# Modulated transformer block: causal grouped-query attention and gated MLP

A Trainium2 kernel in raw Bass, and a series of changes to it. Each change is traced through the code, then its result is given.

The kernel runs one transformer block over 2 sequences of 1024 tokens: modulated layer norms, causal grouped-query attention, and a gated MLP whose weights are rebuilt through Hadamard butterflies. Each engine has its own program in one `block`, and hand-placed semaphores order the engines; `this(s, t, k)` turns a count within a turn into an absolute value. Attention runs as 2 × 4 turns of `b` and `g`, in which the PE and the DVE step through the same list `WALK`. Most matmul operands are split into high and low float32r parts, and PSUM is four two-bank tensors named as `S`, `T` and `X`. The SBUF tensor `prob` holds probabilities in the loops and start-up data such as `wmod_sb` before them.

## The inputs

The reference program's inputs, by name, type and shape:

~~~text
L0_attn_x: float32 [2, 1024, 256]
L0_attn_weight_qkv: float32 [3072, 256]
L0_attn_weight_proj: float32 [256, 2048]
L0_ffn_SU_ug: float32 [256]
L0_ffn_SU_dp: float32 [1024]
L0_ffn_Wscale_ug: float32 [2048]
L0_ffn_Wscale_dp: float32 [256]
L0_ffn_W_up: float32 [1024, 256]
L0_ffn_W_gate: float32 [1024, 256]
L0_ffn_W_down: float32 [256, 1024]
L0_c: float32 [2, 256]
L0_wmod: float32 [256, 1536]
~~~

## The kernel

This version passes the check below. Parts that the changes do not touch are left out, as marked.

~~~python
import numpy as np
import concourse.bass as bass
from concourse import mybir
from contextlib import ExitStack
F32 = mybir.dt.float32
F32R = mybir.dt.float32r
BF16 = mybir.dt.bfloat16
ALU = mybir.AluOpType
ACT = mybir.ActivationFunctionType
AX = mybir.AxisListType
P = 128
B, SEQ, HID = 2, 1024, 256
NKV, QPG, D = 4, 4, 128
INTER = 1024
KH = HID // P
NT = SEQ // P
NM = INTER // P
CH = 512
CT = CH // P
NC_B = SEQ // CH
LP = 2
NP = NT // LP
GW = (QPG + 2) * D
SCALE = float(D) ** -0.5
EPS = 1e-5
MASKED = -1e30
STEPS = [NT - 1 - s for s in range(NT)]
UNITS = [(i, j) for i in STEPS for j in range(i + 1)]
NU = len(UNITS)
LAST = {i: max(n for n, u in enumerate(UNITS) if u[0] == i) for i in STEPS}
SA, CA, GA, SB, CB, GB = range(6)
SCORES_AT = {7: (0, 2, 6, 8), 6: (0, 2, 4, 7), 5: (0, 4, 4, 8), 4: (0, 0, 0, 1), 3: (0, 0, 0, 3), 2: (0, 0, 0, 1), 1: (0, 0, 0, 0)}
PROJECT_AT = 1
KEEP = 1
def walk():
    out = [("C", 0, 0), ("C", 1, 0), ("C", 2, 0), ("C", 3, 0), ("VT", 0, 0), ("C", 4, 0), ("C", 5, 0), ("L", 0, 0)]
    for h in range(QPG):
        out += [("S", STEPS[0], h), ("C", 6 + h, 0)]
    out += [("C", 10, 0), ("S", STEPS[1], 0), ("C", 11, 0)]
    lag = 2
    def values(n):
        out.append(("V", n, 0))
        i, j = UNITS[n]
        if i < STEPS[0] and j == min(PROJECT_AT, i):
            out.append(("Y", i + 1, 0))
    for n, (i, j) in enumerate(UNITS[:-1]):
        out += [("S", i - 1, h) for h in range(QPG) if (n or h) and SCORES_AT[i][h] == 2 * j]
        out.append(("T", n, 0))
        out += [("S", i - 1, h) for h in range(QPG) if (n or h) and SCORES_AT[i][h] == 2 * j + 1]
        if n >= lag:
            values(n - lag)
    out += [("V", NU - 3, 0), ("V", NU - 2, 0), ("T", NU - 1, 0), ("Y", 2, 0), ("V", NU - 1, 0), ("Y", 1, 0), ("Y", 0, 0)]
    return out
WALK = walk()
PIECES = [0, 1, 4, 5, 2, 3]
FIRST = [("P", 0), ("P", 1), ("G", 0), ("P", 2), ("G", 1), ("D", 0), ("P", 3), ("G", 2), ("D", 1), ("P", 4), ("G", 3),
         ("D", 2), ("P", 5), ("G", 4), ("D", 3), ("L", 0), ("G", 5), ("D", 4), ("L", 1), ("G", 6), ("D", 5), ("L", 2),
         ("G", 7), ("L", 3), ("D", 6)]
def halves(i):
    n = (i + 1) * P
    return (2, n // 2) if n > CH else (1, n)
def build(nc, x_in, wqkv, wproj, wmod, c_cols, wug, wdn, su_ug, su_dp, ws_ug, ws_dp, ident_in, mask_in, had_in, out):
    ctx = ExitStack()
    with ctx:
        def sb(name, shape, dt=F32):
            return ctx.enter_context(nc.sbuf_tensor(name, shape, dt))
        def sem(name):
            return ctx.enter_context(nc.semaphore(name))
# ... lines 69 to 83 left out
        w_hi = sb("w_hi", [P, KH, GW], F32R)
        w_lo = sb("w_lo", [P, KH, GW], F32R)
        wp_raw = sb("wp_raw", [P, QPG, HID])
        wp_hi = sb("wp_hi", [P, QPG, HID], F32R)
        wp_lo = sb("wp_lo", [P, QPG, HID], F32R)
        raw_down = sb("raw_down", [P, NM * HID])
        sum_dn, dif_dn = (sb(name, [P, 2, KH, HID])[:, :, :, :] for name in ("sum_down", "dif_down"))
        had_r = [sb(f"had_r{n}", [P, 2 * P], F32R)[:, :] for n in range(2)]
        ga_row = sb("ga_row", [P, B, HID])
        cols = sb("cols", [P, 6, KH, B])
        ident = sb("ident", [P, P])
        ident_b = sb("ident_b", [P, P], BF16)
        mask_b = sb("mask_b", [P, P], BF16)
        nmax = sb("nmax", [P, 2, QPG])
        rsum = sb("rsum", [P, 2, QPG])
        rinv = sb("rinv", [P, 2, QPG])
        xhat0 = sb("xhat", [P, LP, HID])
        h320 = sb("h32", [P, KH, LP * P])
        stats = sb("stats", [P, 2, LP, 6])
# ... lines 103 to 112 left out
        flat = prob[:, :, :, :].rearrange("p a h n -> p (a h n)")
        def part(start, *shape):
            size = int(np.prod(shape))
            names = "abcd"[:len(shape)]
            return flat[:, start:start + size].rearrange(
                f"p ({' '.join(names)}) -> p {' '.join(names)}", **dict(zip(names, shape)))
        vt = prob[:, 1, 0, :]
        xhat = [xhat0, part(0, LP, HID)]
        h32 = [h320, part(512, KH, LP * P)]
        wmod_sb = part(1024, KH, 6 * HID)
        mask_f = part(5120, 1, P)
        guard_a, guard_b = part(5248, B, HID), part(5760, B, HID)
        had_f = part(6272, 2, 2 * P)
        raw = [prob[:, n // 2, n % 2 * 2:n % 2 * 2 + 2, CH:2 * CH] for n in range(4)]
        raw += [raw_down[:, n * KH * CH:(n + 1) * KH * CH].rearrange("p (k n) -> p k n", k=KH) for n in range(2)]
        raw_dn = raw_down[:, :].rearrange("p (a k o n) -> p a k o n", a=2, k=KH, o=2)
        g32, silu, yt = (prob[:, n // 2, n % 2 * 2:n % 2 * 2 + 2, 0:CH] for n in range(3))
        o_out = prob[:, 1, 2, :].rearrange("p (t n) -> p t n", t=CT)
        raw_hi = [w_hi[:, :, 0:CH], o_hi[:, :, :]]
        raw_lo = [w_lo[:, :, 0:CH], o_lo[:, :, :]]
        wu_hi = q_hi[:, :, :].rearrange("p (k b) n -> p k (b n)", k=KH)
        wu_lo = q_lo[:, :, :].rearrange("p (k b) n -> p k (b n)", k=KH)
        wd_hi = [a[:, :].rearrange("p (m n) -> p m n", m=4) for a in (k_hi, k_lo)]
        wd_lo = [a[:, :, :].rearrange("p m d -> p (m d)").rearrange("p (m n) -> p m n", m=4) for a in (v_hi, v_lo)]
        g_hi, g_lo = pt_hi, pt_lo
        psum = [ctx.enter_context(nc.psum_tensor(f"ps{n}", [P, 2 * CH], F32)) for n in range(4)]
        S = [psum[0], psum[1]]
        T = [psum[2][:, 0:CH], psum[2][:, CH:2 * CH]]
        X = [psum[3][:, 0:CH], psum[3][:, CH:2 * CH]]
        O = [X[s % 2] for s in range(NT - 1)] + [psum[1][:, CH:2 * CH]]
# ... lines 143 to 153 left out
        pool_self = sem("pool_self")
        dve_gate, act_gate, pool_gate = sem("dve_gate"), sem("act_gate"), sem("pool_gate")
        ln = [{k: sem(f"ln{r}_{k}") for k in ("stats", "aggr", "vare", "rstd", "xhat", "tr", "h32", "hi", "lo")} for r in range(3)]
        LN_SLOTS = [2, 1, 1]
        qkv_done, qkv_hi, qkv_lo = sem("qkv_done"), sem("qkv_hi"), sem("qkv_lo")
        vt_done, vtr_done, v_hi_s, v_lo_s = sem("vt_done"), sem("vtr_done"), sem("v_hi_done"), sem("v_lo_done")
        s_done, max_done, exp_done = sem("scores_done"), sem("max_done"), sem("exp_done")
        rinv_done, prob_done = sem("rinv_done"), sem("prob_done")
        t_done, pth_done, ptl_done = sem("transposed"), sem("pt_hi_done"), sem("pt_lo_done")
        pv_done, oh_done, ol_done = sem("pv_done"), sem("o_hi_done"), sem("o_lo_done")
        y_done, add_done = sem("y_done"), sem("x_added")
        w_ready, wp_ready = sem("w_ready"), sem("wp_ready")
        raw_s = [sem(f"raw_loaded{n}") for n in range(5)]
        had_s, fly_s = sem("had_loaded"), sem("butterflies")
        rhi_s, rlo_s, fmm_s, fhi_s, wf_ok = (sem("raw_hi_done"), sem("raw_lo_done"), sem("hadamard_done"),
                                             sem("wf_hi"), sem("wf_ready"))
        rlo0_s, rhi1_s = sem("raw_lo_first_done"), sem("raw_hi_second_done")
        gu_s, silu_s, g32_s, ghi_s, g_ok = sem("gate_up_done"), sem("silu_done"), sem("g32_done"), sem("g_hi_done"), sem("g_ready")
        dn_s, yt_s, ytr_s, fin_s, out_s = sem("down_done"), sem("yt_done"), sem("y_transposed"), sem("out_ready"), sem("out_stored")
        PER_PE = {qkv_done: 12, vtr_done: 2, s_done: 32, t_done: NU, pv_done: NU, y_done: NT}
        PER_ACT = {qkv_hi: 10, vt_done: 2, v_hi_s: 2, exp_done: 32, pth_done: NU, oh_done: NT}
        PER_DVE = {qkv_lo: 10, v_lo_s: 2, max_done: 32, rinv_done: 32, ptl_done: NU, ol_done: NT, add_done: NT}
        PER_POOL = {prob_done: 32}
        per = {s.name: n for d in (PER_PE, PER_ACT, PER_DVE, PER_POOL) for s, n in d.items()}
        TURNS = B * NKV
        def this(s, t, k):
            return (t + 1) * per[s.name] + k
        CHUNKS = [("v", 0, 0), ("v", 0, 1), ("k", 0, 0), ("k", 0, 1)]
        CHUNKS += [("q", h, 1) for h in range(QPG)] + [("q", h, 0) for h in range(QPG)]
        def bank(c):
            return psum[c // 2][:, c % 2 * CH:(c % 2 + 1) * CH] if c < 4 else X[c % 2]
        def score_banks(i, h):
            at = 0 if halves(i)[0] == 2 else h // 2 * CH
            return S[h % 2][:, at:at + halves(i)[0] * CH]
        def ln_step(r, b, g, slot):
            if r == 1:
                return b * NKV + g, b * -NT + g * LP + NT, b * -1 + 1, b
            n = g * LN_SLOTS[r] + slot
            return n, r // 2 * NT + n * LP, r // 2, r // 2
        W = [X if n == 1 else T for n in range(len(PIECES))]
        def ln_bank(r, g, slot):
            return T[g % 2] if r == 2 else T[slot]
        block = ctx.enter_context(nc.Block())
        @block.sync
        def _(sp):
            sp.sem_inc(out_s, 16)
            def load_x(c):
                sp.dma_start(x[:, c * CT:(c + 1) * CT, :],
                             x_in[c * CT:(c + 1) * CT, :, :].rearrange("t p n -> p t n")).then_inc(x_in_s[min(c, NC_B)], 16)
            def load_wmod(n):
                part_n = slice((0, 2, 6)[n] * HID, (0, 2, 6)[n + 1] * HID)
                sp.dma_start(wmod_sb[:, :, part_n], wmod[:, part_n].rearrange("(k p) n -> p k n", p=P)).then_inc(wmod_s[n], 16)
            sp.dma_start(sc[:, 0, :, :], c_cols).then_inc(c_s, 16)
            load_x(0)
            load_wmod(0)
            load_x(1)
            load_wmod(1)
            sp.dma_start(w_raw[:, :, :], wqkv[0, :, :].rearrange("p (k n) -> p k n", k=KH)).then_inc(wraw_s, 16)
            load_x(2)
            load_x(3)
            sp.dma_start(had_f, had_in.rearrange("p (a n) -> p a n", a=2)).then_inc(had_s, 16)
            sp.dma_start(raw_down[:, :], wdn).then_inc(raw_s[4], 16)
            with sp.Fori(0, B) as b:
                with sp.Fori(0, NKV) as g:
                    t = b * NKV + g
                    sp.wait_ge(wp_ready, t + 1)
                    sp.dma_start(wp_raw[:, :, :],
                                 wproj[bass.ds(g, 1), :, :].rearrange("a p (h n) -> p (a h) n", h=QPG)).then_inc(wpraw_s, 16)
                    sp.wait_ge(w_ready, t + 1)
                    sp.dma_start(w_raw[:, :, :],
                                 wqkv[bass.ds(g + 1, 1), :, :].rearrange("a p (k n) -> p (a k) n", k=KH)).then_inc(wraw_s, 16)
            wide = sum(i + 1 for i in STEPS if i >= CT)
            sp.wait_ge(t_done, this(t_done, TURNS - 1, wide))
            for n in range(4):
                sp.dma_start(raw[n], wug[n, :, :].rearrange("p (k n) -> p k n", k=KH)).then_inc(raw_s[n], 16)
            with sp.Fori(0, B * NC_B) as c:
                sp.wait_ge(fin_s, (c + 2) * 2)
                sp.dma_start(out[bass.ds(c * CT, CT), :, :].rearrange("t p n -> p t n"), o_out).then_inc(out_s, 16)
            sp.wait_ge(out_s, 16 * (B * NC_B + 1))
        @block.gpsimd
        def _(pool):
            g_ = nc.gpsimd
            pool.sem_inc(prob_done, per["prob_done"])
            pool.sem_inc(wp_ready, 1)
            g_.memset(mhalf[:, :], -0.5).then_inc(pool_self, 1)
            link = [1]
            def ln_rstd(r, b, g, slot):
                n = ln_step(r, b, g, slot)[0]
                pool.wait_ge(ln[r]["vare"], n + 1)
                g_.tensor_tensor(rstd[:, slot, :], vare[:, slot, :], mhalf[:, :], ALU.pow).then_inc(ln[r]["rstd"], 1)
            def ln_low(r, b, g, slot):
                n, block, _, _ = ln_step(r, b, g, slot)
                pool.wait_ge(ln[r]["hi"], n + LN_SLOTS[r] + 1)
                at = bass.ds(block * P, LP * P)
                g_.tensor_tensor(h_lo[:, :, at], h32[slot][:, :, :], h_hi[:, :, at].bitcast(F32), ALU.subtract).then_inc(ln[r]["lo"], 1)
            def split_w():
                g_.tensor_scalar(w_hi[:, :, :], w_raw[:, :, :], 1.0, 1.0, ALU.mult, ALU.mult).then_inc(pool_self, 1)
            for r, slots in enumerate(LN_SLOTS):
                pool.sem_inc(ln[r]["lo"], slots)
            pool.wait_ge(pool_self, 1)
            for slot in range(2):
                ln_rstd(0, 0, 0, slot)
            for slot in range(2):
                ln_rstd(0, 0, 1, slot)
            pool.wait_ge(wraw_s, 16)
            split_w()
            for g in range(NP // 2):
                for slot in range(2):
                    ln_low(0, 0, g, slot)
            pool.wait_ge(raw_s[4], 16)
            a = raw_dn
            g_.tensor_tensor(sum_dn, a[:, :, :, 0, :], a[:, :, :, 1, :], ALU.add)
            g_.tensor_tensor(dif_dn, a[:, :, :, 0, :], a[:, :, :, 1, :], ALU.subtract).then_inc(fly_s, 1)
            pool.wait_ge(gate_ok, 1)
            with pool.Fori(0, B) as b:
                with pool.Fori(0, NKV) as g:
                    t = b * NKV + g
                    ln_rstd(1, b, g, 0)
                    pool.wait_ge(wpraw_s, (t + 1) * 16)
                    g_.tensor_tensor(wp_raw[:, :, :], wp_raw[:, :, :],
                                     ga_row[:, bass.ds(b, 1), :].to_broadcast([P, QPG, HID]), ALU.mult).then_inc(pool_self, 1)
                    pool.wait_ge(y_done, this(y_done, t, 0))
                    pool.wait_ge(pool_self, t * 3 + 3)
                    pool.sem_inc(pool_gate, 1)
                    g_.tensor_scalar(wp_hi[:, :, :], wp_raw[:, :, :], 1.0, 1.0, ALU.mult, ALU.mult).then_inc(pool_self, 1)
                    pool.wait_ge(pool_self, t * 3 + 4)
                    g_.tensor_tensor(wp_lo[:, :, :], wp_raw[:, :, :], wp_hi[:, :, :].bitcast(F32), ALU.subtract).then_inc(wp_ready, 1)
                    ln_low(1, b, g, 0)
                    for s, i in enumerate(STEPS):
                        for h in range(QPG):
                            e = QPG * s + h
                            pool.wait_ge(rinv_done, this(rinv_done, t, e + 1))
                            pool.sem_inc(pool_gate, 1)
                            row = prob[:, s % 2, h, 0:(i + 1) * P]
                            g_.tensor_scalar(row, row, rinv[:, s % 2, h:h + 1], 1.0, ALU.mult, ALU.mult).then_inc(prob_done, 1)
                        if s == 1:
                            pool.wait_ge(wraw_s, (t + 2) * 16)
                            pool.wait_ge(qkv_done, this(qkv_done, t, 12))
                            pool.sem_inc(pool_gate, 1)
                            split_w()
                            pool.wait_ge(pool_self, t * 3 + 5)
                            g_.tensor_tensor(w_lo[:, :, :], w_raw[:, :, :], w_hi[:, :, :].bitcast(F32),
                                             ALU.subtract).then_inc(w_ready, 1)
            def raw_high(n):
                if n >= 2:
                    pool.wait_ge(fmm_s, (n - 1) * KH)
                g_.tensor_scalar(raw_hi[n % 2], raw[PIECES[n]], 1.0, 1.0, ALU.mult, ALU.mult).then_inc(rhi_s, 1)
            pool.wait_ge(raw_s[0], 16)
            raw_high(0)
            pool.wait_ge(rhi_s, 1)
            g_.tensor_tensor(raw_lo[0], raw[0], raw_hi[0].bitcast(F32), ALU.subtract).then_inc(rlo0_s, 1)
            pool.wait_ge(fly_s, 1)
            for one, z in enumerate((sum_dn, dif_dn)):
                g_.tensor_tensor(a[:, 0, :, one, :], z[:, 0, :, :], z[:, 1, :, :], ALU.add)
                last = g_.tensor_tensor(a[:, 1, :, one, :], z[:, 0, :, :], z[:, 1, :, :], ALU.subtract)
            last.then_inc(fly_s, 1)
            pool.wait_ge(fly_s, 2)
            for n in range(2, len(PIECES)):
                if PIECES[n] < 4:
                    pool.wait_ge(raw_s[PIECES[n]], 16)
                raw_high(n)
            ln_rstd(2, 0, 0, 0)
            for n in range(NP):
# ... lines 317 to 320 left out
        def _(act):
# ... lines 322 to 325 left out
            for r, slots in enumerate(LN_SLOTS):
                act.sem_inc(ln[r]["h32"], slots)
                act.sem_inc(ln[r]["hi"], slots)
            act.dma_start(ident[:, :], ident_in).then_inc(ident_s, 16)
            act.wait_ge(c_s, 16)
            a_.activation(sc[:, 1, :, :], sc[:, 0, :, :], ACT.Exp, scale=-1.0).then_inc(silu_e, 1)
            act.dma_start(mask_f[:, 0, :], mask_in).then_inc(small_s, 16)
            act.dma_start(su_u[:, :], su_ug).then_inc(small_s, 16)
            act.dma_start(su_d[:, :], su_dp).then_inc(small_s, 16)
            act.dma_start(ws_u[:, :], ws_ug).then_inc(small_s, 16)
            act.dma_start(ws_d[:, :], ws_dp).then_inc(small_s, 16)
            def ln_modulate(r, b, g, slot):
                n, block, batch, which = ln_step(r, b, g, slot)
# ... lines 339 to 344 left out
                for k in range(KH):
                    for to in (h32[slot][:, k, :], h_hi[:, k, at])[:2 if r == 1 else 1]:
                        last = a_.activation(to, ln_bank(r, g, slot)[:, k * LP * P:(k + 1) * LP * P], ACT.Identity,
                                             scale=cols[:, bass.ds(gain, 1), k, bass.ds(batch, 1)].rearrange("p a b -> p (a b)"),
                                             bias=cols[:, bass.ds(shift, 1), k, bass.ds(batch, 1)].rearrange("p a b -> p (a b)"))
                last.then_inc(ln[r]["hi" if r == 1 else "h32"], 1)
            act.wait_ge(mod_ok, 1)
            for g in range(NP // 2):
                for slot in range(2):
                    ln_modulate(0, 0, g, slot)
            act.wait_ge(small_s, 5 * 16)
            with act.Fori(0, B) as b:
                with act.Fori(0, NKV) as g:
                    t = b * NKV + g
                    def v_high():
                        for n in range(2):
                            act.wait_ge(vtr_done, this(vtr_done, t, n + 1))
                            a_.activation(v_hi[:, 4 * n:4 * n + 4, :].rearrange("p j d -> p (j d)"), T[n],
                                          ACT.Copy).then_inc(v_hi_s, 1)
                    def chunk(c):
                        what, h, half = CHUNKS[c]
                        act.wait_ge(qkv_done, this(qkv_done, t, c + 1))
                        span = slice(half * CH, (half + 1) * CH)
                        if what == "v":
                            a_.activation(vt[:, span], bank(c), ACT.Copy).then_inc(vt_done, 1)
                        elif what == "k":
                            a_.activation(k_hi[:, span], bank(c), ACT.Copy).then_inc(qkv_hi, 1)
                        else:
                            a_.activation(q_hi[:, h, span], bank(c), ACT.Copy, scale=SCALE).then_inc(qkv_hi, 1)
                    waiting = []
                    def exps():
                        while waiting:
                            i, h = waiting.pop(0)
                            s = NT - 1 - i
                            nb, w = halves(i)
                            act.wait_ge(max_done, this(max_done, t, QPG * s + h + 1))
                            a_.activation(prob[:, s % 2, h, 0:nb * w].rearrange("p (a n) -> p a n", a=nb),
                                          score_banks(i, h).rearrange("p (a n) -> p a n", a=nb)[:, :, 0:w],
                                          ACT.Exp, bias=nmax[:, s % 2, h:h + 1],
                                          accum_out=rsum[:, s % 2, h:h + 1]).then_inc(exp_done, 1)
# ... lines 385 to 420 left out
            def gate(c, m):
                act.wait_ge(g32_s, c * NM + m + 1)
                act.wait_ge(gu_s, c * NM + m + 1)
                a_.activation(silu[:, m % 2, :], S[m % 2][:, 0:CH], ACT.Silu,
                              scale=ws_u[:, NM + m:NM + m + 1]).then_inc(silu_s, 1)
            def down_out(c):
                act.wait_ge(ytr_s, c * KH + KH)
                for k in range(KH):
                    act.wait_ge(dn_s, c * KH + k + 1)
                    act.sem_inc(act_gate, 1)
                    a_.activation(yt[:, k, :], X[k], ACT.Identity,
                                  scale=cols[:, GB, k, bass.ds(c // NC_B, 1)]).then_inc(yt_s, 1)
# ... lines 433 to 446 left out
        def _(dve):
# ... lines 448 to 453 left out
            def link(ins):
                count[0] += 1
                ins.then_inc(dve_self, 1)
                dve.wait_ge(dve_self, count[0])
# ... lines 458 to 462 left out
            def guard(dst, tmp1, tmp2):
                link(v_.scalar_tensor_tensor(tmp1, dst, -1.0, dst, ALU.mult, ALU.max))
                link(v_.tensor_scalar(tmp1, tmp1, 0.25, None, ALU.max))
                link(v_.tensor_scalar(tmp2, dst, 0.0, 2.0, ALU.is_ge, ALU.mult))
                return v_.scalar_tensor_tensor(dst, tmp2, -1.0, tmp1, ALU.add, ALU.mult)
            def ln_front(r, b, g, slot):
                s = ln[r]
                n, block, _, _ = ln_step(r, b, g, slot)
                for j in range(LP):
                    last = v_.bn_stats(stats[:, slot, j, :], x[:, bass.ds(block + j, 1), :].rearrange("p a n -> p (a n)"))
                last.then_inc(s["stats"], 1)
                dve.wait_ge(s["stats"], n + 1)
                dve.sem_inc(dve_gate, 1)
                for j in range(LP):
                    last = v_.bn_aggr(mv[:, slot, j, :], stats[:, slot, j, :])
                last.then_inc(s["aggr"], 1)
                dve.wait_ge(s["aggr"], n + 1)
                v_.tensor_scalar(vare[:, slot, :], mv[:, slot, :, 1], EPS, None, ALU.add).then_inc(s["vare"], 1)
            def ln_normalise(r, b, g, slot):
                s = ln[r]
                n, block, _, _ = ln_step(r, b, g, slot)
                dve.wait_ge(s["tr"], n + 1)
                dve.wait_ge(s["rstd"], n + 1)
                for j in range(LP):
                    last = v_.tensor_scalar(xhat[slot][:, j, :], x[:, bass.ds(block + j, 1), :].rearrange("p a n -> p (a n)"),
                                            mv[:, slot, j, 0:1], rstd[:, slot, j:j + 1], ALU.subtract, ALU.mult)
                last.then_inc(s["xhat"], 1)
            def ln_high(r, b, g, slot):
                n, block, _, _ = ln_step(r, b, g, slot)
                dve.wait_ge(ln[r]["h32"], n + LN_SLOTS[r] + 1)
                v_.tensor_copy(h_hi[:, :, block * P:(block + LP) * P], h32[slot][:, :, :]).then_inc(ln[r]["hi"], 1)
            dve.wait_ge(x_in_s[0], 16)
            for slot in range(2):
                ln_front(0, 0, 0, slot)
            for slot in range(2):
                ln_normalise(0, 0, 0, slot)
            dve.wait_ge(x_in_s[1], 16)
            for slot in range(2):
                ln_front(0, 0, 1, slot)
            dve.wait_ge(mod_mm, 1)
            link(v_.tensor_copy(cols[:, 0:2, :, :], S[0][:, 0:2 * KH * B].rearrange("p (v k b) -> p v k b", v=2, k=KH)))
            v_.tensor_scalar(cols[:, CA, :, :], cols[:, CA, :, :], 1.0, None, ALU.add).then_inc(mod_ok, 1)
            for slot in range(2):
                ln_high(0, 0, 0, slot)
            for slot in range(2):
                ln_normalise(0, 0, 1, slot)
            dve.wait_ge(pool_self, 2)
            v_.tensor_tensor(w_lo[:, :, :], w_raw[:, :, :], w_hi[:, :, :].bitcast(F32), ALU.subtract).then_inc(w_ready, 1)
            for slot in range(2):
                ln_high(0, 0, 1, slot)
            dve.wait_ge(mod_mm, 2)
            v_.tensor_copy(ga_row[:, :, :], X[0].rearrange("p (b n) -> p b n", b=B))
            link(v_.tensor_copy(cols[:, SB:GB + 1, :, :], X[1][:, SB * KH * B:(GB + 1) * KH * B].rearrange("p (v k b) -> p v k b", v=3, k=KH)))
            dve.wait_ge(ident_s, 16)
            v_.tensor_copy(ident_b[:, :], ident[:, :])
            dve.wait_ge(had_s, 16)
            for n in range(2):
                v_.tensor_copy(had_r[n], had_f[:, n, :])
            dve.wait_ge(small_s, 5 * 16)
            v_.tensor_copy(mask_b[:, :], mask_f[:, 0, :]).then_inc(consts, 1)
            v_.tensor_scalar(cols[:, CB, :, :], cols[:, CB, :, :], 1.0, None, ALU.add).then_inc(mod_ok, 1)
            guard(ga_row[:, :, :], guard_a, guard_b).then_inc(gate_ok, 1)
            link(guard(cols[:, GB, :, :], sc[:, 2, :, :], sc[:, 3, :, :]))
            link(v_.tensor_tensor(cols[:, GB, :, :], cols[:, GB, :, :],
                                  ws_d[:, :].unsqueeze(2).to_broadcast([P, KH, B]), ALU.mult))
            dve.wait_ge(x_in_s[2], (B - 1) * NC_B * 16)
            with dve.Fori(0, B) as b:
                with dve.Fori(0, NKV) as g:
                    t = b * NKV + g
                    def chunk(c):
                        what, h, half = CHUNKS[c]
                        if what == "v":
                            return
                        span = slice(half * CH, (half + 1) * CH)
                        dve.wait_ge(qkv_hi, this(qkv_hi, t, c - 1))
                        if what == "k":
                            v_.tensor_tensor(k_lo[:, span], bank(c), k_hi[:, span].bitcast(F32), ALU.subtract).then_inc(qkv_lo, 1)
                        else:
                            v_.scalar_tensor_tensor(q_lo[:, h, span], bank(c), SCALE, q_hi[:, h, span].bitcast(F32),
                                                    ALU.mult, ALU.subtract).then_inc(qkv_lo, 1)
                    def v_low():
                        for n in range(2):
                            dve.wait_ge(v_hi_s, this(v_hi_s, t, n + 1))
                            v_.tensor_tensor(v_lo[:, 4 * n:4 * n + 4, :].rearrange("p j d -> p (j d)"), T[n],
                                             v_hi[:, 4 * n:4 * n + 4, :].rearrange("p j d -> p (j d)").bitcast(F32),
                                             ALU.subtract).then_inc(v_lo_s, 1)
                    waiting, fresh = [], False
                    def inverse(left=0):
                        while len(waiting) > left:
                            i, h = waiting.pop(0)
                            s = NT - 1 - i
                            dve.wait_ge(exp_done, this(exp_done, t, QPG * s + h + 1))
                            v_.reciprocal(rinv[:, s % 2, h:h + 1], rsum[:, s % 2, h:h + 1]).then_inc(rinv_done, 1)
                    for what, n, h in WALK:
                        if what == "C":
# ... lines 558 to 562 left out
                            if n == 0:
                                dve.wait_ge(add_done, this(add_done, t, 0))
                                ln_front(1, b, g, 0)
                            if n == 3:
                                ln_normalise(1, b, g, 0)
                        if what == "S":
                            s = NT - 1 - n
                            nb, w = halves(n)
                            dve.wait_ge(s_done, this(s_done, t, QPG * s + h + 1))
                            v_.tensor_reduce(nmax[:, s % 2, h:h + 1],
                                             score_banks(n, h).rearrange("p (a n) -> p a n", a=nb)[:, :, 0:w],
                                             AX.XY, ALU.max, negate=True).then_inc(max_done, 1)
                            inverse()
                            waiting.append((n, h))
                            fresh = True
                        if what == "T":
                            dve.wait_ge(pth_done, this(pth_done, t, n + 1))
                            v_.tensor_tensor(pt_lo[:, n % 3, :], T[n % 2], pt_hi[:, n % 3, :].bitcast(F32),
                                             ALU.subtract).then_inc(ptl_done, 1)
                            i, j = UNITS[n]
                            inverse(KEEP if fresh and j < i else 0)
                            fresh = False
                        if what == "V" and n == LAST[UNITS[n][0]]:
                            s = NT - 1 - UNITS[n][0]
                            dve.wait_ge(oh_done, this(oh_done, t, s + 1))
                            v_.tensor_tensor(o_lo[:, s % 2, :], O[s], o_hi[:, s % 2, :].bitcast(F32),
                                             ALU.subtract).then_inc(ol_done, 1)
                        if what == "Y":
                            s = NT - 1 - n
                            dve.wait_ge(y_done, this(y_done, t, s + 1))
                            row = x[:, bass.ds(b * NT + n, 1), :].rearrange("p a n -> p (a n)")
                            v_.tensor_tensor(row, O[s][:, 0:HID], row, ALU.add).then_inc(add_done, 1)
            def raw_low(n):
                if n == 1:
                    dve.wait_ge(rhi1_s, 1)
                else:
                    dve.wait_ge(rhi_s, n)
                v_.tensor_tensor(raw_lo[n % 2], raw[PIECES[n]], raw_hi[n % 2].bitcast(F32), ALU.subtract).then_inc(rlo_s, 1)
            def weights_low(n):
                piece = PIECES[n]
                for k in range(KH):
                    dve.wait_ge(fhi_s, n * KH + k + 1)
                    if piece < 4:
                        at = slice(piece * CH, (piece + 1) * CH)
                        v_.scalar_tensor_tensor(wu_lo[:, k, at], W[n][k], su_u[:, k:k + 1], wu_hi[:, k, at].bitcast(F32),
                                                ALU.mult, ALU.subtract).then_inc(wf_ok, 1)
                    else:
                        for one in range(2):
# ... lines 611 to 616 left out
            def gated(c, m):
                dve.wait_ge(silu_s, c * NM + m + 1)
                v_.scalar_tensor_tensor(g32[:, m % 2, :], S[m % 2][:, CH:2 * CH], ws_u[:, m:m + 1], silu[:, m % 2, :],
                                        ALU.mult, ALU.mult).then_inc(g32_s, 1)
                dve.wait_ge(g32_s, c * NM + m + 3)
                v_.tensor_copy(g_hi[:, m % 2, :], g32[:, m % 2, :]).then_inc(ghi_s, 1)
                dve.wait_ge(ghi_s, c * NM + m + 1)
                v_.tensor_tensor(g_lo[:, m % 2, :], g32[:, m % 2, :], g_hi[:, m % 2, :].bitcast(F32),
                                 ALU.subtract).then_inc(g_ok, 1)
            def finish(c):
                dve.wait_ge(out_s, (c + 1) * 16)
                for a in range(2):
                    dve.wait_ge(ytr_s, (c + 1) * KH + a + 1)
                    v_.tensor_tensor(o_out[:, 2 * a:2 * a + 2, :], T[a].rearrange("p (j n) -> p j n", j=2),
                                     x[:, bass.ds(c * CT + 2 * a, 2), :], ALU.add).then_inc(fin_s, 1)
# ... lines 632 to 656 left out
        def _(pe):
# ... lines 658 to 661 left out
            def three(dst, w_h, w_l, r_h, r_l, start, stop):
                mm(dst, w_h, r_h, start=start, stop=False)
                mm(dst, w_h, r_l, start=False, stop=False)
                return mm(dst, w_l, r_h, start=False, stop=stop)
            for r, slots in enumerate(LN_SLOTS):
                pe.sem_inc(ln[r]["tr"], slots)
            def modulation(dst, v):
                for k in range(KH):
                    for a in range(KH):
                        last = mm(dst[:, k * B:(k + 1) * B], wmod_sb[:, a, v * HID + k * P:v * HID + (k + 1) * P],
                                  sc[:, 1, a, :], start=a == 0, stop=a == KH - 1)
                return last
            def ln_transpose(r, b, g, slot):
                n = ln_step(r, b, g, slot)[0]
                if r == 0:
                    pe.wait_ge(ln[r]["h32"], n + 1)
                elif r == 2 and n > 0:
                    pe.wait_ge(ln[r]["h32"], n)
                pe.wait_ge(ln[r]["xhat"], n + 1)
                for k in range(KH):
                    for j in range(LP):
                        last = tr(ln_bank(r, g, slot)[:, (k * LP + j) * P:(k * LP + j + 1) * P],
                                  xhat[slot][:, j, k * P:(k + 1) * P], ident[:, :])
                last.then_inc(ln[r]["tr"], 1)
            pe.wait_ge(silu_c, 1)
            pe.wait_ge(wmod_s[0], 16)
            for v in (SA, CA):
                last = modulation(S[0][:, v * KH * B:(v + 1) * KH * B], v)
            last.then_inc(mod_mm, 1)
            pe.wait_ge(ident_s, 16)
            for slot in range(2):
                ln_transpose(0, 0, 0, slot)
            pe.wait_ge(wmod_s[1], 16)
            for v in (SB, CB, GB):
                modulation(X[1][:, v * KH * B:(v + 1) * KH * B], v)
            for slot in range(2):
                ln_transpose(0, 0, 1, slot)
            for b in range(B):
                for a in range(KH):
                    last = mm(X[0][:, b * HID:(b + 1) * HID], scb[:, a, b, :], wmod_sb[:, a, GA * HID:(GA + 1) * HID],
                              start=a == 0, stop=a == KH - 1)
            last.then_inc(mod_mm, 1)
            pe.wait_ge(ln[0]["lo"], NP + LN_SLOTS[0])
            with pe.Fori(0, B) as b:
                with pe.Fori(0, NKV) as g:
                    t = b * NKV + g
                    def chunk(c):
                        what, h, half = CHUNKS[c]
                        if c == 0:
                            pe.wait_ge(exp_done, this(exp_done, t, 0))
                            pe.wait_ge(w_ready, t + 1)
                            pe.wait_ge(ln[1]["lo"], t + 1)
                        elif c == 3:
                            pe.wait_ge(add_done, this(add_done, t, 0))
                        elif c == 4:
                            pe.wait_ge(consts, 1)
                        elif c >= 6:
                            pe.wait_ge(qkv_lo, this(qkv_lo, t, c - 3))
                        at = {"q": h, "k": QPG, "v": QPG + 1}[what] * D
                        span = bass.ds(b * SEQ + half * CH, CH)
# ... lines 722 to 725 left out
                    def v_transpose():
                        pe.wait_ge(ptl_done, this(ptl_done, t, 0))
                        for n in range(2):
                            pe.wait_ge(vt_done, this(vt_done, t, n + 1))
                            for j in range(4):
                                last = tr(T[n][:, j * P:(j + 1) * P], vt[:, (4 * n + j) * P:(4 * n + j + 1) * P], ident[:, :])
                            last.then_inc(vtr_done, 1)
                    for what, n, h in WALK:
# ... lines 734 to 737 left out
                        if what == "L":
                            pe.wait_ge(v_lo_s, this(v_lo_s, t, 1))
                            ln_transpose(1, b, g, 0)
                        if what == "S":
                            s = NT - 1 - n
                            e = QPG * s + h
                            if e < QPG:
                                pe.wait_ge(qkv_lo, this(qkv_lo, t, 3 + e))
                            if e >= 2:
                                pe.wait_ge(exp_done, this(exp_done, t, e - 1 if n >= CT or n == CT - 1 and h < 2 else e - 3))
                            nb, w = halves(n)
                            wide = max(w, 2 * P)
                            q_at = slice(n * P, (n + 1) * P)
                            dst = score_banks(n, h)
                            for a in range(nb):
                                mm(dst[:, a * CH:a * CH + wide], q_hi[:, h, q_at], k_hi[:, a * w:a * w + wide],
                                   start=True, stop=False)
                            at = (nb - 1) * CH + w - P
                            mm(dst[:, at:at + P], ident_b[:, :], mask_b[:, :], start=False, stop=False)
                            for a in range(nb):
                                mm(dst[:, a * CH:a * CH + wide], q_hi[:, h, q_at], k_lo[:, a * w:a * w + wide],
                                   start=False, stop=False)
                            for a in range(nb):
                                last = mm(dst[:, a * CH:a * CH + wide], q_lo[:, h, q_at], k_hi[:, a * w:a * w + wide],
                                          start=False, stop=True)
                            last.then_inc(s_done, 1)
                        if what == "T":
                            i, j = UNITS[n]
                            s = NT - 1 - i
                            if n >= 2:
                                pe.wait_ge(ptl_done, this(ptl_done, t, n - 1))
                            elif n == 1:
                                pe.wait_ge(v_lo_s, this(v_lo_s, t, 2))
                            else:
                                pe.wait_ge(ln[1]["hi"], t + 2)
                            for h in range(QPG):
                                if j == 0:
                                    pe.wait_ge(prob_done, this(prob_done, t, QPG * s + h + 1))
                                last = tr(T[n % 2][:, h * P:(h + 1) * P], prob[:, s % 2, h, j * P:(j + 1) * P], ident[:, :])
                            last.then_inc(t_done, 1)
# ... lines 778 to 816 left out
            def gate_up(c, m):
                pe.wait_ge(g32_s, c * NM + m + 1)
                at = m // 2 * CH + m % 2 * P
                for a in (0, 1):
                    for k in range(KH):
                        col = at + (0 if a else 2 * P)
                        last = three(S[m % 2][:, a * CH:(a + 1) * CH], wu_hi[:, k, col:col + P], wu_lo[:, k, col:col + P],
                                     h_hi[:, k, bass.ds(c * CH, CH)], h_lo[:, k, bass.ds(c * CH, CH)],
                                     k == 0, k == KH - 1)
                last.then_inc(gu_s, 1)
            def down(c, m):
                if m == 0:
                    pe.wait_ge(yt_s, (c + 1) * KH)
                pe.wait_ge(g_ok, c * NM + m + 1)
                for k in range(KH):
                    last = three(X[k], wd_hi[m // 4][:, m % 4, k * P:(k + 1) * P], wd_lo[m // 4][:, m % 4, k * P:(k + 1) * P],
                                 g_hi[:, m % 2, :], g_lo[:, m % 2, :], m == 0, m == NM - 1)
                    if m == NM - 1:
                        last.then_inc(dn_s, 1)
            def back(c):
                pe.wait_ge(yt_s, (c + 2) * KH)
                for a in range(2):
                    pe.wait_ge(fin_s, c * 2 + a + 1)
                    for j in range(2):
                        for k in range(KH):
                            last = tr(T[a][:, j * HID + k * P:j * HID + (k + 1) * P],
                                      yt[:, k, (2 * a + j) * P:(2 * a + j + 1) * P], ident[:, :])
                    last.then_inc(ytr_s, 1)
# ... lines 845 to 873 left out
def kernel(**inputs):
    import concourse.bacc as bacc
    from concourse.bass_utils import run_bass_kernel_spmd
    def get(name):
        return np.asarray(inputs[name])
# ... lines 879 to 901 left out
    for name, a in arrays.items():
        a = np.ascontiguousarray(a)
        feed[f"in_{name}"] = a
        args.append(nc.dram_tensor(f"in_{name}", a.shape, mybir.dt.from_np(a.dtype), kind="ExternalInput").ap())
    args.append(nc.dram_tensor("out_y", (B * NT, P, HID), F32, kind="ExternalOutput").ap())
# ... lines 907 to 910 left out
~~~

## The check

Each version is built for the chip and then run in the instruction-level simulator with its race detector on. The run must end, and the outputs must be finite and agree with the reference within bounds. A version can fail by a data race (a PSUM bank conflict among them), a semaphore race, a deadlock, NaN or inf, wrong values, a read of memory that it has not written, or a refusal by the build. The simulator fills memory that was never written with NaN and refuses most reads of bytes that still belong to an earlier tile.

## Change 1, to the kernel above

~~~diff
--- before.py
+++ after.py
@@ -494,14 +494,14 @@
             dve.wait_ge(x_in_s[0], 16)
             for slot in range(2):
                 ln_front(0, 0, 0, slot)
+            dve.wait_ge(mod_mm, 1)
+            link(v_.tensor_copy(cols[:, 0:2, :, :], X[1][:, 0:2 * KH * B].rearrange("p (v k b) -> p v k b", v=2, k=KH)))
+            v_.tensor_scalar(cols[:, CA, :, :], cols[:, CA, :, :], 1.0, None, ALU.add).then_inc(mod_ok, 1)
             for slot in range(2):
                 ln_normalise(0, 0, 0, slot)
             dve.wait_ge(x_in_s[1], 16)
             for slot in range(2):
                 ln_front(0, 0, 1, slot)
-            dve.wait_ge(mod_mm, 1)
-            link(v_.tensor_copy(cols[:, 0:2, :, :], S[0][:, 0:2 * KH * B].rearrange("p (v k b) -> p v k b", v=2, k=KH)))
-            v_.tensor_scalar(cols[:, CA, :, :], cols[:, CA, :, :], 1.0, None, ALU.add).then_inc(mod_ok, 1)
             for slot in range(2):
                 ln_high(0, 0, 0, slot)
             for slot in range(2):
~~~

The change moves the DVE's copy of the SA and CA columns into `cols` ahead of `ln_normalise(0, 0, 0, slot)` and takes it from `X[1]` in place of `S[0]`. Two things are to be checked: whether `mod_mm` can reach 1 before the first two `xhat` slots are written, and whether `X[1][:, 0:2 * KH * B]` holds the output of `modulation` for SA and CA at that point.

On the PE, `last.then_inc(mod_mm, 1)` for SA and CA follows `pe.wait_ge(silu_c, 1)` and `pe.wait_ge(wmod_s[0], 16)`. The PE's first wait on `ln[0]["xhat"]` is in `ln_transpose`, which it issues after that increment. `mod_mm` therefore reaches 1 without any `xhat` slot, and the moved wait closes no circle.

`modulation` still writes SA and CA into `S[0]`, columns 0 to 7 of `psum[0]`, while `X[1]` is the second half of `psum[3]`. The PE's first writes to `X[1]` are SB, CB and GB, with v = 3, 4, 5 and `KH * B` = 4, so columns 12 to 23. They stand behind `ln_transpose(0, 0, 0, slot)`, which waits for `xhat`. The DVE raises `xhat` in `ln_normalise(0, 0, 0, slot)`, now after the copy, whose end `link` awaits.

The PE is thus held short of `X[1]` until the copy is over. The copy reads columns 0 to 7 of a bank that the kernel has not written, and the SA and CA results stay in `S[0]` unread.

Verdict: it reads memory that it has not written, or goes out of bounds.

Result: the version read memory that it had not written, or went out of bounds.

~~~text
RuntimeError: Attempt to read data for psum tensor ps3 (id: 4) accessed memory that's uninitialized
~~~

## Change 2, to the kernel above

~~~diff
--- before.py
+++ after.py
@@ -126,6 +126,7 @@
         raw = [prob[:, n // 2, n % 2 * 2:n % 2 * 2 + 2, CH:2 * CH] for n in range(4)]
         raw += [raw_down[:, n * KH * CH:(n + 1) * KH * CH].rearrange("p (k n) -> p k n", k=KH) for n in range(2)]
         raw_dn = raw_down[:, :].rearrange("p (a k o n) -> p a k o n", a=2, k=KH, o=2)
+        sum_dn, dif_dn = part(1024, 2, KH, HID), part(2048, 2, KH, HID)
         g32, silu, yt = (prob[:, n // 2, n % 2 * 2:n % 2 * 2 + 2, 0:CH] for n in range(3))
         o_out = prob[:, 1, 2, :].rearrange("p (t n) -> p t n", t=CT)
         raw_hi = [w_hi[:, :, 0:CH], o_hi[:, :, :]]
@@ -157,7 +158,7 @@
         LN_SLOTS = [2, 1, 1]
         qkv_done, qkv_hi, qkv_lo = sem("qkv_done"), sem("qkv_hi"), sem("qkv_lo")
         vt_done, vtr_done, v_hi_s, v_lo_s = sem("vt_done"), sem("vtr_done"), sem("v_hi_done"), sem("v_lo_done")
-        s_done, max_done, exp_done = sem("scores_done"), sem("max_done"), sem("exp_done")
+        s_done, masked, max_done, exp_done = sem("scores_done"), sem("masked"), sem("max_done"), sem("exp_done")
         rinv_done, prob_done = sem("rinv_done"), sem("prob_done")
         t_done, pth_done, ptl_done = sem("transposed"), sem("pt_hi_done"), sem("pt_lo_done")
         pv_done, oh_done, ol_done = sem("pv_done"), sem("o_hi_done"), sem("o_lo_done")
~~~

The change rebinds `sum_dn` and `dif_dn` to slices of `prob` and declares a semaphore `masked` that nothing uses. Two things are to be checked: whether the PE's last read of `wmod_sb` comes before the Pool's first write of `sum_dn` and `dif_dn`, and whether both keep their contents until the butterflies after the attention loops read them.

`part(1024, 2, KH, HID)` covers columns 1024 to 2047 of `flat` and `part(2048, 2, KH, HID)` columns 2048 to 3071; `wmod_sb` covers 1024 to 4095. The PE's last readers of `wmod_sb` are the GA row matmuls into `X[0]`, which for `a` = 0 take columns 1536 to 1791, inside `sum_dn`. They follow `ln_transpose(0, 0, 1, slot)`, and `mod_mm` at 2 marks their end.

Before it writes `sum_dn` the Pool waits for `raw_s[4]` and, in `ln_low`, for `ln[0]["hi"]` up to 6. The sixth count comes from `ln_high(0, 0, 1, 1)`, which the DVE issues ahead of `dve.wait_ge(mod_mm, 2)`. The Pool can therefore write `sum_dn` while the PE still reads the GA rows: a data race on `prob`.

The second butterfly stage reads both after the loops. For i = 7, `exps` writes `prob[:, 0, h, 0:1024]` for four `h`, columns 0 to 4095, so the contents would be lost as well. That second fault lies inside the loops, and the racing write stands before them.

Verdict: it fails with a data race.

Result: the version failed with a data race.

~~~text
RaceCondition: Single-core race (core 0)
WRITE(prob) without proper synchronization with prior op READ(prob) which is PE instruction #39, but this WRITE is only synchronized with PE instructions through #36.
Prior Instruction I-2057 :  PE Matmult out=[dt.float32@ps3_set+256:[[1024, 128], [1, 256]]] in=[dt.float32@prob_set+1536:[[8192, 128], [1, 256]], dt.float32@scb_set+128:[[512, 128], [1, 128]]] start_tensor_calc=True stop_tensor_calc=False tile_size=(128, 128) tile_position=(0, 0) 
Current Instruction I-150 :  PL TensorTensor wait:S[raw_loaded4]>=16 out=[dt.float32@prob_set+1024:[[8192, 128], [1, 1024]]] in=[dt.float32@raw_down_set:[[2048, 128], [512, 4], [1, 256]], dt.float32@raw_down_set+256:[[2048, 128], [512, 4], [1, 256]]] op=AluOpType.add 
~~~

## Change 3, to the kernel above

~~~diff
--- before.py
+++ after.py
@@ -29,9 +29,6 @@
 NU = len(UNITS)
 LAST = {i: max(n for n, u in enumerate(UNITS) if u[0] == i) for i in STEPS}
 SA, CA, GA, SB, CB, GB = range(6)
-SCORES_AT = {7: (0, 2, 6, 8), 6: (0, 2, 4, 7), 5: (0, 4, 4, 8), 4: (0, 0, 0, 1), 3: (0, 0, 0, 3), 2: (0, 0, 0, 1), 1: (0, 0, 0, 0)}
-PROJECT_AT = 1
-KEEP = 1
 def walk():
     out = [("C", 0, 0), ("C", 1, 0), ("C", 2, 0), ("C", 3, 0), ("VT", 0, 0), ("C", 4, 0), ("C", 5, 0), ("L", 0, 0)]
     for h in range(QPG):
@@ -41,12 +38,13 @@
     def values(n):
         out.append(("V", n, 0))
         i, j = UNITS[n]
-        if i < STEPS[0] and j == min(PROJECT_AT, i):
+        if i < STEPS[0] and j == min(1, i):
             out.append(("Y", i + 1, 0))
     for n, (i, j) in enumerate(UNITS[:-1]):
-        out += [("S", i - 1, h) for h in range(QPG) if (n or h) and SCORES_AT[i][h] == 2 * j]
         out.append(("T", n, 0))
-        out += [("S", i - 1, h) for h in range(QPG) if (n or h) and SCORES_AT[i][h] == 2 * j + 1]
+        for h in range(QPG):
+            if i and (n or h) and j == (h * (i + 1) // (QPG + 1) if i > 4 else 0):
+                out.append(("S", i - 1, h))
         if n >= lag:
             values(n - lag)
     out += [("V", NU - 3, 0), ("V", NU - 2, 0), ("T", NU - 1, 0), ("Y", 2, 0), ("V", NU - 1, 0), ("Y", 1, 0), ("Y", 0, 0)]
@@ -87,7 +85,6 @@
         wp_hi = sb("wp_hi", [P, QPG, HID], F32R)
         wp_lo = sb("wp_lo", [P, QPG, HID], F32R)
         raw_down = sb("raw_down", [P, NM * HID])
-        sum_dn, dif_dn = (sb(name, [P, 2, KH, HID])[:, :, :, :] for name in ("sum_down", "dif_down"))
         had_r = [sb(f"had_r{n}", [P, 2 * P], F32R)[:, :] for n in range(2)]
         ga_row = sb("ga_row", [P, B, HID])
         cols = sb("cols", [P, 6, KH, B])
@@ -126,6 +123,7 @@
         raw = [prob[:, n // 2, n % 2 * 2:n % 2 * 2 + 2, CH:2 * CH] for n in range(4)]
         raw += [raw_down[:, n * KH * CH:(n + 1) * KH * CH].rearrange("p (k n) -> p k n", k=KH) for n in range(2)]
         raw_dn = raw_down[:, :].rearrange("p (a k o n) -> p a k o n", a=2, k=KH, o=2)
+        sum_dn, dif_dn = part(1024, 2, KH, HID), part(2048, 2, KH, HID)
         g32, silu, yt = (prob[:, n // 2, n % 2 * 2:n % 2 * 2 + 2, 0:CH] for n in range(3))
         o_out = prob[:, 1, 2, :].rearrange("p (t n) -> p t n", t=CT)
         raw_hi = [w_hi[:, :, 0:CH], o_hi[:, :, :]]
@@ -253,17 +251,24 @@
             pool.wait_ge(pool_self, 1)
             for slot in range(2):
                 ln_rstd(0, 0, 0, slot)
+            pool.wait_ge(wraw_s, 16)
+            split_w()
             for slot in range(2):
                 ln_rstd(0, 0, 1, slot)
-            pool.wait_ge(wraw_s, 16)
-            split_w()
             for g in range(NP // 2):
                 for slot in range(2):
                     ln_low(0, 0, g, slot)
             pool.wait_ge(raw_s[4], 16)
+            pool.wait_ge(mod_mm, 2)
             a = raw_dn
             g_.tensor_tensor(sum_dn, a[:, :, :, 0, :], a[:, :, :, 1, :], ALU.add)
             g_.tensor_tensor(dif_dn, a[:, :, :, 0, :], a[:, :, :, 1, :], ALU.subtract).then_inc(fly_s, 1)
+            pool.wait_ge(fly_s, 1)
+            for one, z in enumerate((sum_dn, dif_dn)):
+                g_.tensor_tensor(a[:, 0, :, one, :], z[:, 0, :, :], z[:, 1, :, :], ALU.add)
+                last = g_.tensor_tensor(a[:, 1, :, one, :], z[:, 0, :, :], z[:, 1, :, :], ALU.subtract)
+            last.then_inc(fly_s, 1)
+            pool.wait_ge(fly_s, 2)
             pool.wait_ge(gate_ok, 1)
             with pool.Fori(0, B) as b:
                 with pool.Fori(0, NKV) as g:
@@ -302,12 +307,6 @@
             raw_high(0)
             pool.wait_ge(rhi_s, 1)
             g_.tensor_tensor(raw_lo[0], raw[0], raw_hi[0].bitcast(F32), ALU.subtract).then_inc(rlo0_s, 1)
-            pool.wait_ge(fly_s, 1)
-            for one, z in enumerate((sum_dn, dif_dn)):
-                g_.tensor_tensor(a[:, 0, :, one, :], z[:, 0, :, :], z[:, 1, :, :], ALU.add)
-                last = g_.tensor_tensor(a[:, 1, :, one, :], z[:, 0, :, :], z[:, 1, :, :], ALU.subtract)
-            last.then_inc(fly_s, 1)
-            pool.wait_ge(fly_s, 2)
             for n in range(2, len(PIECES)):
                 if PIECES[n] < 4:
                     pool.wait_ge(raw_s[PIECES[n]], 16)
@@ -329,7 +328,7 @@
             act.dma_start(ident[:, :], ident_in).then_inc(ident_s, 16)
             act.wait_ge(c_s, 16)
             a_.activation(sc[:, 1, :, :], sc[:, 0, :, :], ACT.Exp, scale=-1.0).then_inc(silu_e, 1)
-            act.dma_start(mask_f[:, 0, :], mask_in).then_inc(small_s, 16)
+            act.dma_start(mask_f[:, :], mask_in).then_inc(small_s, 16)
             act.dma_start(su_u[:, :], su_ug).then_inc(small_s, 16)
             act.dma_start(su_d[:, :], su_dp).then_inc(small_s, 16)
             act.dma_start(ws_u[:, :], ws_ug).then_inc(small_s, 16)
@@ -494,14 +493,14 @@
             dve.wait_ge(x_in_s[0], 16)
             for slot in range(2):
                 ln_front(0, 0, 0, slot)
+            dve.wait_ge(mod_mm, 1)
+            link(v_.tensor_copy(cols[:, 0:2, :, :], X[1][:, 0:2 * KH * B].rearrange("p (v k b) -> p v k b", v=2, k=KH)))
+            v_.tensor_scalar(cols[:, CA, :, :], cols[:, CA, :, :], 1.0, None, ALU.add).then_inc(mod_ok, 1)
             for slot in range(2):
                 ln_normalise(0, 0, 0, slot)
             dve.wait_ge(x_in_s[1], 16)
             for slot in range(2):
                 ln_front(0, 0, 1, slot)
-            dve.wait_ge(mod_mm, 1)
-            link(v_.tensor_copy(cols[:, 0:2, :, :], S[0][:, 0:2 * KH * B].rearrange("p (v k b) -> p v k b", v=2, k=KH)))
-            v_.tensor_scalar(cols[:, CA, :, :], cols[:, CA, :, :], 1.0, None, ALU.add).then_inc(mod_ok, 1)
             for slot in range(2):
                 ln_high(0, 0, 0, slot)
             for slot in range(2):
@@ -580,7 +579,7 @@
                             v_.tensor_tensor(pt_lo[:, n % 3, :], T[n % 2], pt_hi[:, n % 3, :].bitcast(F32),
                                              ALU.subtract).then_inc(ptl_done, 1)
                             i, j = UNITS[n]
-                            inverse(KEEP if fresh and j < i else 0)
+                            inverse(0)
                             fresh = False
                         if what == "V" and n == LAST[UNITS[n][0]]:
                             s = NT - 1 - UNITS[n][0]
@@ -686,7 +685,7 @@
             pe.wait_ge(silu_c, 1)
             pe.wait_ge(wmod_s[0], 16)
             for v in (SA, CA):
-                last = modulation(S[0][:, v * KH * B:(v + 1) * KH * B], v)
+                last = modulation(X[1][:, v * KH * B:(v + 1) * KH * B], v)
             last.then_inc(mod_mm, 1)
             pe.wait_ge(ident_s, 16)
             for slot in range(2):
~~~

The change rewrites the score schedule in `walk`, moves `sum_dn` and `dif_dn` into `prob` with both butterfly stages before the loops, and passes SA and CA through `X[1]`. Two things are to be checked: whether the bytes of `sum_dn` and `dif_dn` have no other live user, `wmod_sb` or `exps`, meanwhile, and whether the DVE's copy from `X[1]` precedes the PE's next write to that bank.

`sum_dn` and `dif_dn` occupy columns 1024 to 3071 of `flat`, inside `wmod_sb` (1024 to 4095). The Pool writes them after `pool.wait_ge(mod_mm, 2)`, and the second increment sits on the last GA row matmul. The Trainium skill, "TensorE: Matmul & The Clock Gate", states that matmuls complete in program order, so every read of `wmod_sb` is over. The Pool passes `pool.wait_ge(fly_s, 2)` before the loops. `exps` needs scores; the first `S` follows `L`, which waits for `ln[1]["xhat"]` = 1, and that needs `rstd` from `ln_rstd(1, b, g, 0)`, issued after `fly_s` is 2. The pair is dead before probabilities arrive.

`modulation` writes SA and CA to columns 0 to 7 of `X[1]`. The DVE's copy stands before `ln_normalise(0, 0, 0, slot)`, and `link` waits for its end. The PE reaches SB, CB and GB past `ln_transpose(0, 0, 0, slot)`, which waits for `xhat` from those calls, so the read precedes the next write.

In `walk`, row 6's remaining scores follow row 7's units j = 1, 3 and 4, ahead of row 6's first `T`. The lower rows' scores likewise stand among the units of the row before, and the `exp_done` count that an `S` awaits, `e - 1` or `e - 3`, names scores earlier in the list. `inverse(0)` waits for `exp_done` of scores whose `max_done` the DVE has already issued.

Verdict: it passes the check.

Result: the version passed the check.

## Change 4, on top of change 3

~~~diff
--- before.py
+++ after.py
@@ -199,14 +199,14 @@
                 sp.dma_start(x[:, c * CT:(c + 1) * CT, :],
                              x_in[c * CT:(c + 1) * CT, :, :].rearrange("t p n -> p t n")).then_inc(x_in_s[min(c, NC_B)], 16)
             def load_wmod(n):
-                part_n = slice((0, 2, 6)[n] * HID, (0, 2, 6)[n + 1] * HID)
-                sp.dma_start(wmod_sb[:, :, part_n], wmod[:, part_n].rearrange("(k p) n -> p k n", p=P)).then_inc(wmod_s[n], 16)
+                half = slice(n * 3 * HID, (n + 1) * 3 * HID)
+                sp.dma_start(wmod_sb[:, :, half], wmod[:, half].rearrange("(k p) n -> p k n", p=P)).then_inc(wmod_s[n], 16)
             sp.dma_start(sc[:, 0, :, :], c_cols).then_inc(c_s, 16)
             load_x(0)
             load_wmod(0)
             load_x(1)
+            sp.dma_start(w_raw[:, :, :], wqkv[0, :, :].rearrange("p (k n) -> p k n", k=KH)).then_inc(wraw_s, 16)
             load_wmod(1)
-            sp.dma_start(w_raw[:, :, :], wqkv[0, :, :].rearrange("p (k n) -> p k n", k=KH)).then_inc(wraw_s, 16)
             load_x(2)
             load_x(3)
             sp.dma_start(had_f, had_in.rearrange("p (a n) -> p a n", a=2)).then_inc(had_s, 16)
@@ -511,7 +511,7 @@
                 ln_high(0, 0, 1, slot)
             dve.wait_ge(mod_mm, 2)
             v_.tensor_copy(ga_row[:, :, :], X[0].rearrange("p (b n) -> p b n", b=B))
-            link(v_.tensor_copy(cols[:, SB:GB + 1, :, :], X[1][:, SB * KH * B:(GB + 1) * KH * B].rearrange("p (v k b) -> p v k b", v=3, k=KH)))
+            link(v_.tensor_copy(cols[:, 2:6, :, :], X[1][:, 2 * KH * B:6 * KH * B].rearrange("p (v k b) -> p v k b", v=4, k=KH)))
             dve.wait_ge(ident_s, 16)
             v_.tensor_copy(ident_b[:, :], ident[:, :])
             dve.wait_ge(had_s, 16)
@@ -690,15 +690,15 @@
             pe.wait_ge(ident_s, 16)
             for slot in range(2):
                 ln_transpose(0, 0, 0, slot)
-            pe.wait_ge(wmod_s[1], 16)
-            for v in (SB, CB, GB):
-                modulation(X[1][:, v * KH * B:(v + 1) * KH * B], v)
+            for b in range(B):
+                for a in range(KH):
+                    mm(X[0][:, b * HID:(b + 1) * HID], scb[:, a, b, :], wmod_sb[:, a, GA * HID:(GA + 1) * HID],
+                       start=a == 0, stop=a == KH - 1)
             for slot in range(2):
                 ln_transpose(0, 0, 1, slot)
-            for b in range(B):
-                for a in range(KH):
-                    last = mm(X[0][:, b * HID:(b + 1) * HID], scb[:, a, b, :], wmod_sb[:, a, GA * HID:(GA + 1) * HID],
-                              start=a == 0, stop=a == KH - 1)
+            pe.wait_ge(wmod_s[1], 16)
+            for v in (GA, SB, CB, GB):
+                last = modulation(X[1][:, v * KH * B:(v + 1) * KH * B], v)
             last.then_inc(mod_mm, 1)
             pe.wait_ge(ln[0]["lo"], NP + LN_SLOTS[0])
             with pe.Fori(0, B) as b:
~~~

The change splits the `wmod` load into equal halves, issues `w_raw` earlier, moves the GA row matmuls ahead of the second half, and adds GA to the columns copied into `cols`. Two things are to be checked: whether the GA slice of `wmod_sb` lies within the bytes that `wmod_s[0]` covers, and whether `mod_mm` at 2 implies that `X[0]` and `X[1][:, 2 * KH * B:6 * KH * B]` are complete.

`half` is columns 0 to 767 of each `k` for n = 0 and 768 to 1535 for n = 1. GA is 2, so the row matmuls read columns 512 to 767. The PE passed `pe.wait_ge(wmod_s[0], 16)` before SA, and one DMA raises that semaphore by the full 16. The GA slice is therefore landed when the row matmuls read it. The earlier `w_raw` load counts on its own `wraw_s`.

The PE now issues four row matmuls into `X[0]`, then, after `pe.wait_ge(wmod_s[1], 16)`, `modulation` for v = 2 to 5 into columns 8 to 23 of `X[1]`. The increment that takes `mod_mm` to 2 sits on the last GB matmul. The Trainium skill, "TensorE: Matmul & The Clock Gate", has matmuls complete in program order, so 2 implies both banks. The DVE copies columns 8 to 23, 16 values for `cols[:, 2:6, :, :]`, all written.

The DVE's SA and CA copy from `X[1]` ends before it raises the `xhat` that `ln_transpose(0, 0, 0, slot)` awaits, so the new writes follow it. GB is also the last read of `wmod_sb`, which keeps `pool.wait_ge(mod_mm, 2)` sufficient.

Verdict: it passes the check.

Result: the version passed the check.

## Change 5, to the kernel above

~~~diff
--- before.py
+++ after.py
@@ -29,7 +29,7 @@
 NU = len(UNITS)
 LAST = {i: max(n for n, u in enumerate(UNITS) if u[0] == i) for i in STEPS}
 SA, CA, GA, SB, CB, GB = range(6)
-SCORES_AT = {7: (0, 2, 6, 8), 6: (0, 2, 4, 7), 5: (0, 4, 4, 8), 4: (0, 0, 0, 1), 3: (0, 0, 0, 3), 2: (0, 0, 0, 1), 1: (0, 0, 0, 0)}
+SCORES_AT = {7: (0, 2, 6, 8), 6: (0, 2, 4, 8), 5: (0, 2, 4, 6), 4: (0, 0, 0, 0), 3: (0, 0, 0, 0), 2: (0, 0, 0, 0), 1: (0, 0, 0, 0)}
 PROJECT_AT = 1
 KEEP = 1
 def walk():
@@ -87,7 +87,6 @@
         wp_hi = sb("wp_hi", [P, QPG, HID], F32R)
         wp_lo = sb("wp_lo", [P, QPG, HID], F32R)
         raw_down = sb("raw_down", [P, NM * HID])
-        sum_dn, dif_dn = (sb(name, [P, 2, KH, HID])[:, :, :, :] for name in ("sum_down", "dif_down"))
         had_r = [sb(f"had_r{n}", [P, 2 * P], F32R)[:, :] for n in range(2)]
         ga_row = sb("ga_row", [P, B, HID])
         cols = sb("cols", [P, 6, KH, B])
@@ -126,6 +125,7 @@
         raw = [prob[:, n // 2, n % 2 * 2:n % 2 * 2 + 2, CH:2 * CH] for n in range(4)]
         raw += [raw_down[:, n * KH * CH:(n + 1) * KH * CH].rearrange("p (k n) -> p k n", k=KH) for n in range(2)]
         raw_dn = raw_down[:, :].rearrange("p (a k o n) -> p a k o n", a=2, k=KH, o=2)
+        sum_dn, dif_dn = part(1024, 2, KH, HID), part(2048, 2, KH, HID)
         g32, silu, yt = (prob[:, n // 2, n % 2 * 2:n % 2 * 2 + 2, 0:CH] for n in range(3))
         o_out = prob[:, 1, 2, :].rearrange("p (t n) -> p t n", t=CT)
         raw_hi = [w_hi[:, :, 0:CH], o_hi[:, :, :]]
@@ -253,17 +253,24 @@
             pool.wait_ge(pool_self, 1)
             for slot in range(2):
                 ln_rstd(0, 0, 0, slot)
+            pool.wait_ge(wraw_s, 16)
+            split_w()
             for slot in range(2):
                 ln_rstd(0, 0, 1, slot)
-            pool.wait_ge(wraw_s, 16)
-            split_w()
             for g in range(NP // 2):
                 for slot in range(2):
                     ln_low(0, 0, g, slot)
             pool.wait_ge(raw_s[4], 16)
+            pool.wait_ge(mod_mm, 2)
             a = raw_dn
             g_.tensor_tensor(sum_dn, a[:, :, :, 0, :], a[:, :, :, 1, :], ALU.add)
             g_.tensor_tensor(dif_dn, a[:, :, :, 0, :], a[:, :, :, 1, :], ALU.subtract).then_inc(fly_s, 1)
+            pool.wait_ge(fly_s, 1)
+            for one, z in enumerate((sum_dn, dif_dn)):
+                g_.tensor_tensor(a[:, 0, :, one, :], z[:, 0, :, :], z[:, 1, :, :], ALU.add)
+                last = g_.tensor_tensor(a[:, 1, :, one, :], z[:, 0, :, :], z[:, 1, :, :], ALU.subtract)
+            last.then_inc(fly_s, 1)
+            pool.wait_ge(fly_s, 2)
             pool.wait_ge(gate_ok, 1)
             with pool.Fori(0, B) as b:
                 with pool.Fori(0, NKV) as g:
@@ -302,12 +309,6 @@
             raw_high(0)
             pool.wait_ge(rhi_s, 1)
             g_.tensor_tensor(raw_lo[0], raw[0], raw_hi[0].bitcast(F32), ALU.subtract).then_inc(rlo0_s, 1)
-            pool.wait_ge(fly_s, 1)
-            for one, z in enumerate((sum_dn, dif_dn)):
-                g_.tensor_tensor(a[:, 0, :, one, :], z[:, 0, :, :], z[:, 1, :, :], ALU.add)
-                last = g_.tensor_tensor(a[:, 1, :, one, :], z[:, 0, :, :], z[:, 1, :, :], ALU.subtract)
-            last.then_inc(fly_s, 1)
-            pool.wait_ge(fly_s, 2)
             for n in range(2, len(PIECES)):
                 if PIECES[n] < 4:
                     pool.wait_ge(raw_s[PIECES[n]], 16)
@@ -500,7 +501,7 @@
             for slot in range(2):
                 ln_front(0, 0, 1, slot)
             dve.wait_ge(mod_mm, 1)
-            link(v_.tensor_copy(cols[:, 0:2, :, :], S[0][:, 0:2 * KH * B].rearrange("p (v k b) -> p v k b", v=2, k=KH)))
+            link(v_.tensor_copy(cols[:, 0:2, :, :], X[1][:, 0:2 * KH * B].rearrange("p (v k b) -> p v k b", v=2, k=KH)))
             v_.tensor_scalar(cols[:, CA, :, :], cols[:, CA, :, :], 1.0, None, ALU.add).then_inc(mod_ok, 1)
             for slot in range(2):
                 ln_high(0, 0, 0, slot)
@@ -686,7 +687,7 @@
             pe.wait_ge(silu_c, 1)
             pe.wait_ge(wmod_s[0], 16)
             for v in (SA, CA):
-                last = modulation(S[0][:, v * KH * B:(v + 1) * KH * B], v)
+                last = modulation(X[1][:, v * KH * B:(v + 1) * KH * B], v)
             last.then_inc(mod_mm, 1)
             pe.wait_ge(ident_s, 16)
             for slot in range(2):
~~~

The change alters `SCORES_AT`, places `sum_dn` and `dif_dn` in `prob` with the butterflies finished before the loops, and passes SA and CA through `X[1]`. Two things are to be checked: whether every wait in the new `WALK` order can be met by instructions that precede it on the other engines, and whether the copy from `X[1]` is ordered before the PE's SB, CB and GB writes to that bank.

`SCORES_AT` now puts row 5's scores at j = 0, 1, 2, 4 of row 6, row 4's at j = 0, 1, 2, 3 of row 5, and those of the rows below at j = 0. Every score of row i - 1 stands before that row's first `T`, and its `exp_done` count, `e - 1` or `e - 3`, names scores earlier in `WALK`. The new order asks for nothing later in the list.

`modulation` writes SA and CA to `X[1]` and raises `mod_mm` to 1. The DVE first runs `ln_normalise(0, 0, 0, slot)`, which takes `ln[0]["xhat"]` to 2, next `ln_front(0, 0, 1, slot)`, and only then the copy. With `xhat` at 2 the PE can finish `ln_transpose(0, 0, 0, slot)`, pass `wmod_s[1]` and write SB, CB and GB to columns 12 to 23 of `X[1]`.

Of the PE's progress the copy waits for `mod_mm` 1 alone, and the PE does not wait for the copy before those writes. `X[1]` is 512 fp32 columns, one bank. The Trainium skill, "PSUM — Partial Sum Buffer", states that two engines in one bank and quadrant collide even at disjoint columns. The DVE's read of columns 0 to 7 is unordered with the PE's writes to columns 12 to 23.

Verdict: it fails with a data race.

Result: the version failed with a data race.

~~~text
PsumBankConflict: PSUM bank conflict (core 0): DVE READ(ps3) and the earlier PE WRITE(ps3) both use PSUM bank 7, partitions 0-31, and nothing orders them: the earlier instruction is PE instruction #24 and engine DVE is only synchronized with PE instructions through #8. Two engines may not access one 2048-byte PSUM bank within the same 32-partition quadrant at the same time, reads included and whether or not their bytes overlap (here partitions 0-127 on PE and 0-127 on DVE): the bank is one single-ported RAM per partition and the hardware does not arbitrate. On trn2 the NEFF runs to completion and NRT reports TRAINIUM_NC_ERROR_TYPE_PSUM_COLLISION (NRT_EXEC_COMPLETED_WITH_ERR, code 1004), a colliding read can return corrupted data and a colliding Activation or DVE write is mostly dropped; measured for every pairing of a PE write, an Activation read or write and a DVE read or write in one block, clean across quadrants and across banks. Order the two with a semaphore wait, or put them on different banks. (neuron-cc's scheduler fences such pairs, in a pass concourse does not run; Tile serializes the accesses to each PSUM bank.)
[cut]
~~~
